# A change to a kernel

A Trainium2 kernel in raw Bass. Each change is traced through the code before it is run; then its result is given, and at the end why.

## The inputs

From the reference program:

~~~python
kernel_name = 'mk_early_fusion_d1_tok_img1024_r4_b0065a'
~~~

The reference program's inputs, by name, type and shape:

~~~text
x: float32 [16, 3, 112, 112]
txt: float32 [16, 32, 256]
L0_tok_Wp: float32 [768, 256]
L0_tok_bp: float32 [256]
L0_tok_ln1_g: float32 [768]
L0_tok_ln1_b: float32 [768]
L0_tok_ln2_g: float32 [256]
L0_tok_ln2_b: float32 [256]
L0_attn_qkv_w: float32 [3072, 256]
L0_attn_out_w: float32 [256, 1024]
L0_attn_bias_p: float32 [16, 1, 1]
L0_attn_bias_a: float32 [16, 1, 1]
L0_attn_rope_freqs: float32 [32]
L0_ffn_w_gate: float32 [768, 256]
L0_ffn_w_up: float32 [768, 256]
L0_ffn_w_down: float32 [256, 768]
~~~

## The kernel

This version passes the check below. Parts that the changes do not touch are left out, as marked.

~~~python
from contextlib import ExitStack
import numpy as np
import concourse.bass as bass
from concourse import mybir
F32 = mybir.dt.float32
F32R = mybir.dt.float32r
I32 = mybir.dt.int32
ACT = mybir.ActivationFunctionType
ALU = mybir.AluOpType
AXX = mybir.AxisListType.X
P = 128
BATCHES, CHANNELS, IMG, PATCH = 16, 3, 112, 16
SIDE = IMG // PATCH
IMG_TOK = SIDE * SIDE
TXT_TOK = 32
TOK = IMG_TOK + TXT_TOK
FEAT = PATCH * PATCH * CHANNELS
FEAT_T = FEAT // P
DM = 256
DM_T = DM // P
HEADS, HD = 16, 64
HALF = HD // 2
INNER = HEADS * HD
INNER_T = INNER // P
FFN = 768
FFN_T = FFN // P
GROUP = 4
GROUPS = BATCHES // GROUP
GTOK = GROUP * TOK
UNITS = 4
UHEADS = HEADS // UNITS
STEPS = 2 * UNITS
ITEMS = 8
TOK_TILES = BATCHES // 2
SEAT = 64
TILE_ROWS = SEAT + IMG_TOK
QBLOCK = 32
QT = 2 * FFN_T
QPART = (QT * DM + DM_T * FFN) // GROUPS
EPS = 1e-5
SCORE_SCALE = 1.0 / float(np.sqrt(HD))
WPART = DM_T * 3 * INNER // (TOK_TILES // 2)
WMAX = 7.0
ACTMAX = 32767.0
SIGLEVELS = 65536.0
TINY = 1e-12
RINT = 12582912.0
AO_SLOTS = {1: 0, 2: 2}
X2_SLOTS = (3, 4)
X_SLOTS = (4, 5)
EARLY_SLOT, LATE_SLOT = 0, 2
EARLY_FILLS = 4
PI = 3.1415925
TWO_PI = 2.0 * float(np.pi)
PI_A = 6.28125
PI_B = float(np.float32(np.round((TWO_PI - PI_A) * 2.0**21) / 2.0**21))
PI_C = float(np.float32(TWO_PI - PI_A - PI_B))
BANK_S = 0
BANK_PT = 2
BANK_O = 4
BANK_PJ = 6
def build(nc, patches, txt, wp, cols, rows, wqkv, wo, wgu, wdn, out):
    ctx = ExitStack()
    with ctx:
        def sb(name, shape, dt=F32, where=ctx):
            return where.enter_context(nc.sbuf_tensor(name, shape, dt))
# ... lines 67 to 113 left out
        xh = sb("xh", [P, DM_T, GTOK], F32R, att)
        xl = sb("xl", [P, DM_T, GTOK], F32R, att)
        xn = sb("xn", [P, GROUP, DM], where=att)
# ... lines 117 to 152 left out
        fx.close()
        fo_h = sb("fo_h", [P, GROUPS, FFN_T * GTOK], F32R)
        gate_i, up_i, sig_i, x_i = (t[:, :, :].bitcast(I32) for t in (gate, up, sig, ffn_x))
        ps = ctx.enter_context(nc.psum_tensor("ps", [P, 8, 512], F32))
        names = (
# ... lines 158 to 160 left out
            "tables_ready high_ready low_ready wo_ready vstep prologue_v prologue_a "
            "ln_stats ln_rstd x_normed x_transposed xh_ready xl_ready proj_done roped swapped0 swapped1 "
            "qk_ready v_ready scores_done biased maxed exped p_transposed pt_ready pv_done "
            "o_summed o_normed o_transposed oth_ready otl_ready ao_done h_added ln2_stats ln2_rstd x2_normed "
            "x2_transposed x2_copied xmax_ready q_max q_scaled q_rounded q_done "
            "fw_transposed fw_high fw_low max_ready max_shared scales_ready fx_high fx_rounded fx_ready gu_done gu_maxed "
# ... lines 167 to 169 left out
        S = {n: ctx.enter_context(nc.semaphore(n)) for n in names}
        patches_in = [ctx.enter_context(nc.semaphore(f"patches_in{t}")) for t in range(TOK_TILES)]
        block = ctx.enter_context(nc.Block())
        PER = dict(
            ln_stats=2 * GROUP + 1, ln_rstd=1, x_normed=GROUP, x_transposed=1, xh_ready=1, xl_ready=1,
            proj_done=UNITS * ITEMS, roped=UNITS * UHEADS, swapped0=UNITS // 2 * 64, swapped1=UNITS // 2 * 64,
            qk_ready=UNITS * UHEADS, v_ready=UNITS * GROUP, scores_done=STEPS, biased=STEPS, maxed=STEPS,
            exped=STEPS, p_transposed=2 * STEPS, pt_ready=2 * STEPS, pv_done=2 * STEPS,
            o_summed=2 * STEPS, o_normed=2 * STEPS, o_transposed=2 * STEPS, oth_ready=2 * STEPS,
            otl_ready=2 * STEPS, ao_done=GROUP, h_added=GROUP, ln2_stats=2 * GROUP + 1, ln2_rstd=1,
            x2_normed=GROUP, x2_transposed=1, x2_copied=1, xmax_ready=1, q_max=3, q_scaled=1, q_rounded=2, q_done=1,
            down_done=DM_T, yt_ready=DM_T,
            tok_normed=2, tok_transposed=2, tok_evac=2, tok_product=2, tok_y=2, tok_stats2=2)
        SEEDS = dict(tok_transposed=2, tok_product=2, tok_evac=2, tok_y=2, biased=1, exped=2, p_transposed=4,
                     pt_ready=2, pv_done=6, o_transposed=2, otl_ready=2, qk_ready=8,
                     scores_done=4, yt_ready=DM_T, g2_ready=2, swapped0=16, swapped1=16, x2_copied=1, ao_done=4, gu_copied=2, yt_transposed=1,
                     y_added=1)
        def at(i, name, n):
            return i * PER.get(name, 1) + (SEEDS.get(name, 0) + n)
        def turns(eng, turn):
            turn(-1, False, False, True)
            turn(0, True, False, True)
            with eng.Fori(1, GROUPS - 1, 1) as g:
                turn(g, True, True, True)
            turn(GROUPS - 1, True, True, False)
            turn(GROUPS, False, True, False)
        def has(n, now, prev):
            return (now if n >= 0 else prev) and n < STEPS
        def items_of(n, half, now, nxt):
            unit = n // 2 + 1
            if not (nxt if unit == UNITS else now):
                return []
            first = 4 * (n % 2) + 2 * half
            return [(unit, first), (unit, first + 1)]
        def tenants(n, now, prev, nxt):
            qa, qb = items_of(n, 0, now, nxt), items_of(n, 1, now, nxt)
            out = [("item", u, k) for u, k in qa]
            if n in AO_SLOTS and prev:
                out.append(("ao", AO_SLOTS[n], 0))
            out += [("item", u, k) for u, k in qb]
            if n in AO_SLOTS and prev:
                out.append(("ao", AO_SLOTS[n] + 1, 0))
            return out
        def item_bank(u, k):
            n = 2 * (u - 1) + k // UHEADS
            return BANK_PJ + (k + (n in AO_SLOTS and k % UHEADS >= 2)) % 2
        def ao_bank(j):
            return BANK_PJ + j % 2
        def steps_view(ap, cols):
            return ap.rearrange("p (j x) -> p j x", j=cols)
        def o_t_view(jj):
            return ps[:, BANK_O + jj, OT_AT:OT_AT + 2 * TOK].rearrange("p (c x) -> p c x", c=2)
        def o_rows(n):
            u = n % STEPS // 2
            return slice(2 * u, 2 * u + 2)
        def fill_view(r):
            return ps[:, r % 4, :]
        def weight_fill(gu, dn, r):
            if r < 2 * QT // 4:
                c, q = r // (QT // 4), r % (QT // 4)
                return gu[:, c, 512 * q:512 * q + 512]
            m = 2 * (r - 2 * QT // 4)
            return dn[:, m:m + 2, :].rearrange("p m d -> p (m d)")
        def of(g):
            return slice(g * GTOK, (g + 1) * GTOK)
        def flat(t):
            return t[:, :, :].rearrange("p c d -> p (c d)")
        def q_blocks(g):
            return wq[:, bass.ts(g, QPART)].rearrange("p (b i) -> p b i", i=QBLOCK)
        def by_block(ap):
            return ap[:, :].unsqueeze(2).broadcast_to([P, QPART // QBLOCK, QBLOCK])
        def over(ap, n, rows=slice(0, P)):
            return ap[rows, :].unsqueeze(1).broadcast_to([rows.stop - rows.start, n, DM])
        @block.sync
        def _(sp):
# ... lines 245 to 255 left out
            sp.wait_ge(S["prologue_a"], 1)
            def turn(g, now, prev, nxt):
                for n in range(0, STEPS, 2):
                    for u, _ in items_of(n, 0, now, nxt)[:1]:
                        swapped = f"swapped{u % 2}"
                        sp.wait_ge(S["roped"], at(g, "roped", UHEADS * (u + 1)))
                        sp.wait_ge(S["qk_ready"], at(g, "qk_ready", UHEADS * (u - 1)))
                        for q in range(4):
                            sp.dma_start(rsx[32 * q:32 * q + 32, u % 2], rs[32 * (q ^ 1):32 * (q ^ 1) + 32, u % 2]) \
                                .then_inc(S[swapped], 16)
# ... lines 266 to 272 left out
        def _(pool):
# ... lines 274 to 290 left out
            def turn(g, now, prev, nxt):
                def carry(n):
                    nc.gpsimd.tensor_tensor(idle[:, n:n + 1], neg_half[:, 0:1], neg_half[:, 0:1], ALU.mult)
                def root(of, rooted, group, m, r):
                    pool.wait_ge(S[of], at(group, of, PER[of]))
                    nc.gpsimd.tensor_tensor(r[0:TOK, :], m[0:TOK, :, 1], neg_half[0:TOK, 0:GROUP], ALU.pow) \
                        .then_inc(S[rooted], 1)
                for n in range(STEPS):
                    if n == X2_SLOTS[0] and prev:
                        root("ln2_stats", "ln2_rstd", g - 1, mv_f, rstd_f)
                    if n == X_SLOTS[0] and nxt:
                        root("ln_stats", "ln_rstd", g + 1, mv, rstd)
                    for u, k in items_of(n, 1, now, nxt)[1:]:
                        if k < UHEADS:
                            swapped = f"swapped{u % 2}"
                            pool.wait_ge(S[swapped], at(g, swapped, 64 * (u // 2 + 1)))
                            for i in range(UHEADS):
                                nc.gpsimd.tensor_tensor(qk[:, u % 2, i, :], qk[:, u % 2, i, :], rsx[:, u % 2, i, :],
                                                        ALU.add).then_inc(S["qk_ready"], 1)
                    if n == 1 and now:
                        pool.wait_ge(S["q_max"], at(g, "q_max", 3))
                        carry(0)
                        nc.gpsimd.tensor_tensor(q_blocks(g), q_blocks(g), by_block(qinv), ALU.mult) \
                            .then_inc(S["q_scaled"], 1)
                    if n == 3 and now:
                        pool.wait_ge(S["q_rounded"], at(g, "q_rounded", 2))
                        carry(1)
# ... lines 318 to 320 left out
            def share_max(n):
                pool.wait_ge(S["max_ready"], n + 1)
                nc.gpsimd.partition_all_reduce(gall[:, n:n + 1], gred[:, n:n + 1], P, bass.bass_isa.ReduceOp.max) \
                    .then_inc(S["max_shared"], 1)
            def to_integers(dst, src, factor):
                return nc.gpsimd.tensor_scalar(dst, src, factor, 0.0, ALU.mult, ALU.add)
            share_max(0)
            pool.wait_ge(S["scales_ready"], 1)
# ... lines 329 to 332 left out
            def round_gate(g):
                to_integers(gate_i[:, g, :], gate[:, g, :], scal[:, K_GATE:K_GATE + 1]).then_inc(S["gate_rounded"], 1)
# ... lines 335 to 354 left out
        def _(act):
# ... lines 356 to 370 left out
            with nc.scalar.Fori(0, TOK_TILES // 2, 1) as i:
                for t in range(2):
                    act.wait_ge(S["tok_transposed"], at(i, "tok_transposed", t + 1))
                    act.wait_ge(S["tok_product"], at(i, "tok_product", t - 1))
                    nc.scalar.activation(xnt[:, t, 0:4, :], ps[:, 2 * t, 0:4 * P].rearrange("p (c x) -> p c x", c=4),
                                         ACT.Copy)
                    nc.scalar.activation(xnt[:, t, 4:6, :],
                                         ps[:, 2 * t + 1, 0:2 * P].rearrange("p (c x) -> p c x", c=2), ACT.Copy) \
                        .then_inc(S["tok_evac"], 1)
                nc.scalar.activation(flat(wqkv_h)[:, bass.ts(i, WPART)], wraw[:, bass.ts(i, WPART)], ACT.Copy) \
                    .then_inc(S["high_ready"], 1)
                for t in range(2):
                    act.wait_ge(S["tok_product"], at(i, "tok_product", t + 1))
                    nc.scalar.activation(ytok[:, 2 * i + t, :], ps[:, 4 + t, 0:DM], ACT.Copy).then_inc(S["tok_y"], 1)
            act.wait_ge(S["low_ready"], TOK_TILES // 2)
            act.dma_start(wraw[:, 0:INNER_T * DM].rearrange("p (c d) -> p c d", c=INNER_T),
                          wo.rearrange("(c p) d -> p c d", p=P)).then_inc(S["wo_in"], 16)
            act.wait_ge(S["wo_in"], 16)
            nc.scalar.activation(flat(wo_h), wraw[:, 0:INNER_T * DM], ACT.Copy).then_inc(S["wo_ready"], 1)
            act.wait_ge(S["prologue_v"], 1)
            nc.scalar.activation(scal[:, 15:16], ones[:, 0:1], ACT.Copy).then_inc(S["prologue_a"], 1)
            def high_weights(fills):
                for r in fills:
                    act.wait_ge(S["fw_transposed"], r + 1)
                    nc.scalar.activation(weight_fill(wgu_h, wdn_h, r), fill_view(r), ACT.Copy) \
                        .then_inc(S["fw_high"], 1)
            def turn(g, now, prev, nxt):
                def v_item(u, k):
                    j = k - UHEADS
                    act.wait_ge(S["proj_done"], at(g, "proj_done", ITEMS * u + k + 1))
                    act.wait_ge(S["pv_done"], at(g, "pv_done", 4 * (u - 1)))
                    nc.scalar.activation(v[0:TOK, u % 2, j, :, 0:HD],
                                         ps[0:TOK, item_bank(u, k), 0:UHEADS * HD].rearrange("p (h d) -> p h d", h=UHEADS),
                                         ACT.Copy).then_inc(S["v_ready"], 1)
                def o_high(n):
                    for jj in range(2):
                        j = 2 * (n % 2) + jj
                        act.wait_ge(S["o_transposed"], at(g, "o_transposed", 2 * n + jj + 1))
                        if n % STEPS < 2:
                            act.wait_ge(S["ao_done"], at(g, "ao_done", j + 1 - GROUP))
                        nc.scalar.activation(oth[:, o_rows(n), j * TOK:(j + 1) * TOK],
                                             o_t_view(jj), ACT.Copy).then_inc(S["oth_ready"], 1)
                def p_evac(n):
                    for jj in range(2):
                        act.wait_ge(S["p_transposed"], at(g, "p_transposed", 2 * n + jj + 1))
                        act.wait_ge(S["pv_done"], at(g, "pv_done", 2 * n + jj - 1))
                        nc.scalar.activation(pt[0:TOK, jj, :, :],
                                             ps[0:TOK, BANK_PT + jj, 0:UHEADS * TOK].rearrange("p (h x) -> p h x", h=UHEADS),
                                             ACT.Copy).then_inc(S["pt_ready"], 1)
                def exps(n):
                    act.wait_ge(S["maxed"], at(g, "maxed", n + 1))
                    act.wait_ge(S["p_transposed"], at(g, "p_transposed", 2 * (n - 1)))
                    for i in range(2 * UHEADS):
                        last = nc.scalar.activation(pr[0:TOK, n % 2, i, :], s[0:TOK, n % 2, i, :], ACT.Exp,
                                                    bias=nmax[0:TOK, n % 2, i:i + 1], scale=1.0)
                    last.then_inc(S["exped"], 1)
                for n in range(STEPS):
                    if has(n - 2, now, prev):
                        o_high(n - 2)
                    for u, k in items_of(n, 0, now, nxt):
                        if k >= UHEADS:
                            v_item(u, k)
                    if has(n - 1, now, prev):
                        p_evac(n - 1)
                    for u, k in items_of(n, 1, now, nxt):
                        if k >= UHEADS:
                            v_item(u, k)
                    if has(n, now, prev):
                        exps(n)
                    if n == EARLY_SLOT and not now and prev:
                        high_weights(range(EARLY_FILLS))
                    if n == LATE_SLOT and not now and prev:
                        high_weights(range(EARLY_FILLS, WFILLS - 1))
                    if n == X2_SLOTS[1] and prev:
                        act.wait_ge(S["x2_transposed"], at(g - 1, "x2_transposed", 1))
                        nc.scalar.activation(ffn_x[:, :, bass.ts(g - 1, GTOK)], ps[:, BANK_PJ:BANK_PJ + 2, 0:GTOK],
                                             ACT.Copy).then_inc(S["x2_copied"], 1)
                    if n == X_SLOTS[1] and nxt:
                        act.wait_ge(S["x_transposed"], at(g + 1, "x_transposed", 1))
                        nc.scalar.activation(xh[:, :, :], ps[:, BANK_PJ:BANK_PJ + 2, 0:GTOK], ACT.Copy) \
                            .then_inc(S["xh_ready"], 1)
            turns(act, turn)
            high_weights(range(WFILLS - 1, WFILLS))
            act.wait_ge(S["scales_ready"], 1)
            for g in range(GROUPS):
                nc.scalar.activation(fxh[:, :, of(g)], ffn_x[:, :, of(g)], ACT.Copy, scale=scal[:, I_X:I_X + 1]) \
                    .then_inc(S["fx_high"], 1)
            def gu_copy(which, g, half):
                dst = (gate, up)[which][:, g, half * (FFN_T // 2) * GTOK:(half + 1) * (FFN_T // 2) * GTOK]
                act.wait_ge(S["gu_maxed"], 2 * g + (2 * GROUPS * which + half + 1))
                nc.scalar.activation(dst.rearrange("p (m x) -> p m x", m=FFN_T // 2),
                                     ps[:, 3 * half:3 * half + 3, 0:GTOK], ACT.Copy).then_inc(S["gu_copied"], 1)
            with nc.scalar.Fori(0, GROUPS, 1) as g:
                gu_copy(0, g, 0)
# ... lines 465 to 467 left out
            for g in range(GROUPS):
# ... lines 469 to 473 left out
                gu_copy(1, g, 1)
            nc.scalar.activation(scal[:, 15:16], ones[:, 0:1], ACT.Copy, scale=scal[:, S_GATE:S_GATE + 1])
            act.wait_ge(S["scales_ready"], 4)
            with nc.scalar.Fori(0, GROUPS, 1) as g:
                nc.scalar.activation(gate_i[:, g, :], gate[:, g, :], ACT.Copy, scale=scal[:, K_G2:K_G2 + 1]) \
                    .then_inc(S["g2_rounded"], 1)
            act.wait_ge(S["scales_ready"], 5)
            for g in range(GROUPS):
                nc.scalar.activation(fo_h[:, g, :], gate[:, g, :], ACT.Copy, scale=scal[:, K_O:K_O + 1]) \
                    .then_inc(S["o_high"], 1)
            with nc.scalar.Fori(0, GROUPS, 1) as g:
# ... lines 485 to 490 left out
        def _(pe):
            def mm(o, lhsT, rhs, start=True, stop=True):
                return nc.tensor.matmul(o, lhsT, rhs, start=start, stop=stop)
            def three_pass(o, parts, first=True):
                n = 0
                for lh, ll, rh, rl in parts:
                    for a, b in ((lh, rl), (ll, rh), (lh, rh)):
                        n += 1
                        last = mm(o, a, b, start=(n == 1), stop=(n == 3 * len(parts)))
                return last
# ... lines 501 to 524 left out
            def fill_weights(fills):
                pe.wait_ge(S["q_done"], GROUPS)
                for r in fills:
                    if r >= 4:
                        pe.wait_ge(S["fw_low"], r - 3)
                    for i in range(4):
                        if r < 2 * QT // 4:
                            c, t = r // (QT // 4), 4 * (r % (QT // 4)) + i
                            src = wq_gu[:, t, c * P:(c + 1) * P]
                        else:
                            m = 2 * (r - 2 * QT // 4) + i // 2
                            src = wq_dn[:, i % 2, m * P:(m + 1) * P]
                        last = nc.tensor.transpose(ps[:, r % 4, i * P:(i + 1) * P], src, ident[:, :])
                    last.then_inc(S["fw_transposed"], 1)
            def turn(g, now, prev, nxt):
                def freed(tenant):
                    what, a, k = tenant
                    if what == "ao":
                        pe.wait_ge(S["h_added"], at(g, "h_added", a + 1 - GROUP))
                    elif k < UHEADS:
                        pe.wait_ge(S["roped"], at(g, "roped", UHEADS * a + k + 1))
                    else:
                        pe.wait_ge(S["v_ready"], at(g, "v_ready", GROUP * a + k - UHEADS + 1))
                def item(u, k):
                    if k < UHEADS:
                        col = (k // 2) * INNER + (2 * (u % UNITS) + k % 2) * P
                        last = three_pass(ps[:, item_bank(u, k), 0:GTOK], [
                            (wqkv_h[:, c, col:col + P], wqkv_l[:, c, col:col + P], xh[:, c, :], xl[:, c, :])
                            for c in range(DM_T)])
                    else:
                        j = k - UHEADS
                        t0, col = j * TOK, 2 * INNER + u % UNITS * UHEADS * HD
                        last = three_pass(ps[0:TOK, item_bank(u, k), 0:UHEADS * HD], [
                            (xh[:, c, t0:t0 + TOK], xl[:, c, t0:t0 + TOK],
                             wqkv_h[:, c, col:col + UHEADS * HD], wqkv_l[:, c, col:col + UHEADS * HD])
                            for c in range(DM_T)])
                    last.then_inc(S["proj_done"], 1)
                def scores(n):
                    u = n // 2
                    pe.wait_ge(S["qk_ready"], at(g, "qk_ready", UHEADS * (u + 1)))
                    pe.wait_ge(S["biased"], at(g, "biased", n))
                    for jj in range(2):
                        t0 = (2 * (n % 2) + jj) * TOK
                        for pair in range(2):
                            for e in range(2):
                                rows = slice(HD * e, HD * e + HD)
                                c0 = (2 * jj + pair) * TOK
                                last = mm(ps[0:TOK, BANK_S + e, c0:c0 + TOK], qk[rows, u % 2, pair, t0:t0 + TOK],
                                          qk[rows, u % 2, 2 + pair, t0:t0 + TOK])
                    last.then_inc(S["scores_done"], 1)
                def p_transpose(n):
                    pe.wait_ge(S["exped"], at(g, "exped", n + 1))
                    for jj in range(2):
                        pe.wait_ge(S["pt_ready"], at(g, "pt_ready", 2 * n + jj - 1))
                        for hh in range(UHEADS):
                            i = 4 * (hh % 2) + 2 * jj + hh // 2
                            last = nc.tensor.transpose(ps[0:TOK, BANK_PT + jj, hh * TOK:(hh + 1) * TOK],
                                                       pr[0:TOK, n % 2, i, :], ident[0:TOK, 0:TOK])
                        last.then_inc(S["p_transposed"], 1)
                def values(n):
                    u = n // 2
                    pe.wait_ge(S["v_ready"], at(g, "v_ready", GROUP * (u + 1)))
                    for jj in range(2):
                        j = 2 * (n % 2) + jj
                        pe.wait_ge(S["pt_ready"], at(g, "pt_ready", 2 * n + jj + 1))
                        pe.wait_ge(S["otl_ready"], at(g, "otl_ready", 2 * n + jj - 1))
                        for hh in range(UHEADS):
                            last = mm(ps[0:TOK, BANK_O + jj, hh * (HD + 1):(hh + 1) * (HD + 1)], pt[0:TOK, jj, hh, :],
                                      v[0:TOK, u % 2, j, hh, :])
                        last.then_inc(S["pv_done"], 1)
                def o_transpose(n):
                    for jj in range(2):
                        pe.wait_ge(S["o_normed"], at(g, "o_normed", 2 * n + jj + 1))
                        for c in range(2):
                            o = ps[:, BANK_O + jj, OT_AT + c * TOK:OT_AT + (c + 1) * TOK]
                            last = nc.tensor.transpose(o, on[0:TOK, jj, c * P:(c + 1) * P], ident[0:TOK, 0:TOK])
                        last.then_inc(S["o_transposed"], 1)
                def transpose_group(src, ready, group):
                    for j in range(GROUP):
                        pe.wait_ge(S[ready], at(group, ready, j + 1))
                        for c in range(DM_T):
                            last = nc.tensor.transpose(ps[:, BANK_PJ + c, j * TOK:(j + 1) * TOK],
                                                       src[0:TOK, j, c * P:(c + 1) * P], ident[0:TOK, 0:TOK])
                    return last
                def output_projection(j):
                    t0 = j * TOK
                    pe.wait_ge(S["otl_ready"], at(g - 1, "otl_ready", 2 * (STEPS - 2) + j + 1))
                    three_pass(ps[0:TOK, ao_bank(j), 0:DM], [
                        (oth[:, c, t0:t0 + TOK], otl[:, c, t0:t0 + TOK], wo_h[:, c, :], wo_l[:, c, :])
                        for c in range(INNER_T)]).then_inc(S["ao_done"], 1)
                held = {}
                if now:
                    held = {item_bank(0, k): ("item", 0, k) for k in (ITEMS - 2, ITEMS - 1)}
                def take(tenant):
                    what, a, k = tenant
                    b = ao_bank(a) if what == "ao" else item_bank(a, k)
                    if b in held:
                        freed(held[b])
                    held[b] = tenant
                    output_projection(a) if what == "ao" else item(a, k)
                for n in range(STEPS):
                    line = tenants(n, now, prev, nxt)
                    half = len(line) // 2
                    if has(n, now, prev):
                        scores(n)
                    if has(n - 2, now, prev):
                        o_transpose(n - 2)
                    for tenant in line[:half]:
                        take(tenant)
                    if has(n - 1, now, prev):
                        p_transpose(n - 1)
                    for tenant in line[half:]:
                        take(tenant)
                    if has(n - 1, now, prev):
                        values(n - 1)
                    if n == EARLY_SLOT and not now and prev:
                        fill_weights(range(EARLY_FILLS))
                    if n == LATE_SLOT and not now and prev:
                        fill_weights(range(EARLY_FILLS, WFILLS - 1))
                    if n == X2_SLOTS[1] and prev:
                        for b in held:
                            freed(held[b])
                        transpose_group(xn2, "x2_normed", g - 1).then_inc(S["x2_transposed"], 1)
                        held = {}
                        pe.wait_ge(S["x2_copied"], at(g - 1, "x2_copied", 1))
                    if n == X_SLOTS[1] and nxt:
                        for b in held:
                            freed(held[b])
                        transpose_group(xn, "x_normed", g + 1).then_inc(S["x_transposed"], 1)
                        held = {}
                        pe.wait_ge(S["xl_ready"], at(g + 1, "xl_ready", 1))
            turns(pe, turn)
            fill_weights(range(WFILLS - 1, WFILLS))
            pe.wait_ge(S["fw_low"], WFILLS)
            for which in range(2):
                with nc.tensor.Fori(0, GROUPS, 1) as g:
                    if which == 0:
                        pe.wait_ge(S["fx_ready"], g + 1)
                    for half in range(2):
                        pe.wait_ge(S["gu_copied"], 2 * g + (2 * GROUPS * which + half - 1 + SEEDS["gu_copied"]))
                        for b in range(3):
                            col = (which * FFN_T + 3 * half + b) * P
                            last = three_pass(ps[:, 3 * half + b, 0:GTOK], [
                                (wgu_h[:, c, col:col + P], wgu_l[:, c, col:col + P],
                                 fxh[:, c, bass.ts(g, GTOK)], fxl[:, c, bass.ts(g, GTOK)]) for c in range(DM_T)])
                        last.then_inc(S["gu_done"], 1)
            with nc.tensor.Fori(0, GROUPS, 1) as g:
                pe.wait_ge(S["fo_ready"], g + 1)
                for mo in range(DM_T):
                    pe.wait_ge(S["yt_ready"], at(g, "yt_ready", mo + 1 - DM_T))
                    three_pass(ps[:, mo, 0:GTOK], [
                        (wdn_h[:, m, mo * P:(mo + 1) * P], wdn_l[:, m, mo * P:(mo + 1) * P],
                         fo_h[:, g, m * GTOK:(m + 1) * GTOK], fo_l[:, g, m * GTOK:(m + 1) * GTOK])
                        for m in range(FFN_T)]).then_inc(S["down_done"], 1)
                pe.wait_ge(S["y_added"], at(g, "y_added", 0))
# ... lines 680 to 687 left out
        def _(dve):
            V = nc.vector
            count = [0]
            def link(ins):
                count[0] += 1
                ins.then_inc(S["vstep"], 1)
                dve.wait_ge(S["vstep"], count[0])
# ... lines 695 to 721 left out
            for t in range(TOK_TILES):
                dve.wait_ge(patches_in[t], 16 * (2 if t < TOK_TILES - 1 else 3))
                for c in range(2):
                    last = V.bn_stats(stat1[:, t, c, :], xin[:, t, c * FEAT // 2:(c + 1) * FEAT // 2])
# ... lines 726 to 737 left out
            with V.Fori(0, TOK_TILES // 2, 1) as i:
                for t in range(2):
                    dve.wait_ge(S["tok_transposed"], at(i, "tok_transposed", t - 1))
                    V.tensor_scalar(xnorm[:, t, :], xin[:, 2 * i + t, :], mv1[:, 2 * i + t, 0:1],
                                    rstd1[:, bass.ds(2 * i + t, 1)], ALU.subtract, ALU.mult).then_inc(S["tok_normed"], 1)
                dve.wait_ge(S["high_ready"], i + 1)
                V.tensor_tensor(flat(wqkv_l)[:, bass.ts(i, WPART)], wraw[:, bass.ts(i, WPART)],
# ... lines 745 to 776 left out
            def low_weights(fills):
                for r in fills:
                    dve.wait_ge(S["fw_high"], r + 1)
                    V.tensor_tensor(weight_fill(wgu_l, wdn_l, r), fill_view(r),
                                    weight_fill(wgu_h, wdn_h, r).bitcast(F32), ALU.subtract).then_inc(S["fw_low"], 1)
            def turn(g, now, prev, nxt):
                def statistics(group, st, m, stats):
                    for j in range(GROUP):
                        V.bn_stats(st[0:TOK, j, :], h[0:TOK, GROUP * group + j, :]).then_inc(S[stats], 1)
                    dve.wait_ge(S[stats], at(group, stats, GROUP))
                    V.memset(scal[:, 14:15], 0.0)
                    for j in range(GROUP):
                        V.bn_aggr(m[0:TOK, j, :], st[0:TOK, j, :]).then_inc(S[stats], 1)
                    dve.wait_ge(S[stats], at(group, stats, 2 * GROUP))
                    V.tensor_scalar(m[0:TOK, :, 1], m[0:TOK, :, 1], EPS, None, ALU.add).then_inc(S[stats], 1)
                def norm(group, m, r, dst, rooted, normed):
                    dve.wait_ge(S[rooted], at(group, rooted, 1))
                    for j in range(GROUP):
                        V.tensor_scalar(dst[0:TOK, j, :], h[0:TOK, GROUP * group + j, :], m[0:TOK, j, 0:1],
                                        r[0:TOK, j:j + 1], ALU.subtract, ALU.mult).then_inc(S[normed], 1)
                def rope(u, k):
                    dve.wait_ge(S["proj_done"], at(g, "proj_done", ITEMS * u + k + 1))
                    swapped = f"swapped{u % 2}"
                    if k == 0:
                        dve.wait_ge(S[swapped], at(g, swapped, 64 * (u // 2)))
                        dve.wait_ge(S["scores_done"], at(g, "scores_done", 2 * (u - 1)))
                    src = steps_view(ps[:, item_bank(u, k), 0:GTOK], GROUP)
                    for table, dst in ((rope_s, rs), (rope_c, qk)):
                        t = table[:, k // 2, :].unsqueeze(1).broadcast_to([P, GROUP, TOK])
                        last = V.tensor_tensor(steps_view(dst[:, u % 2, k, :], GROUP), src, t, ALU.mult)
                    last.then_inc(S["roped"], 1)
                def bias_and_max(n):
                    dve.wait_ge(S["scores_done"], at(g, "scores_done", n + 1))
                    dve.wait_ge(S["exped"], at(g, "exped", n - 1))
                    u = n // 2
                    kb = kbias[0:TOK, UHEADS * u:UHEADS * (u + 1), :].rearrange("p (e q) x -> p e (q x)", e=2)
                    V.tensor_tensor(s[0:TOK, n % 2, :, :].rearrange("p (e j q) x -> p e j (q x)", e=2, j=2),
                                    ps[0:TOK, BANK_S:BANK_S + 2, 0:UHEADS * TOK].rearrange("p e (j x) -> p e j x", j=2),
                                    kb.unsqueeze(2).broadcast_to([TOK, 2, 2, 2 * TOK]), ALU.add) \
                        .then_inc(S["biased"], 1)
                    dve.wait_ge(S["biased"], at(g, "biased", n + 1))
                    V.tensor_reduce(nmax[0:TOK, n % 2, :], s[0:TOK, n % 2, :, :], axis=AXX, op=ALU.max, negate=True) \
                        .then_inc(S["maxed"], 1)
                def o_low(n):
                    for jj in range(2):
                        j = 2 * (n % 2) + jj
                        dve.wait_ge(S["oth_ready"], at(g, "oth_ready", 2 * n + jj + 1))
                        at_ = (slice(None), o_rows(n), slice(j * TOK, (j + 1) * TOK))
                        V.tensor_tensor(otl[at_], o_t_view(jj), oth[at_].bitcast(F32), ALU.subtract) \
                            .then_inc(S["otl_ready"], 1)
                def normalise(n):
                    for jj in range(2):
                        dve.wait_ge(S["pv_done"], at(g, "pv_done", 2 * n + jj + 1))
                        o = ps[0:TOK, BANK_O + jj, 0:UHEADS * (HD + 1)].rearrange("p (h x) -> p h x", h=UHEADS)
                        V.reciprocal(rsum[0:TOK, jj, :], o[:, :, HD]).then_inc(S["o_summed"], 1)
                        dve.wait_ge(S["o_summed"], at(g, "o_summed", 2 * n + jj + 1))
                        dve.wait_ge(S["o_transposed"], at(g, "o_transposed", 2 * n + jj - 1))
                        V.tensor_tensor(on[0:TOK, jj, :].rearrange("p (h x) -> p h x", h=UHEADS), o[:, :, 0:HD],
                                        rsum[0:TOK, jj, :].unsqueeze(2).broadcast_to([TOK, UHEADS, HD]), ALU.mult) \
                            .then_inc(S["o_normed"], 1)
                def residual(j):
                    b = GROUP * (g - 1) + j
                    dve.wait_ge(S["ao_done"], at(g - 1, "ao_done", j + 1))
                    V.tensor_tensor(h[0:TOK, b, :], h[0:TOK, b, :], ps[0:TOK, ao_bank(j), 0:DM], ALU.add) \
                        .then_inc(S["h_added"], 1)
                for n in range(STEPS):
                    if has(n, now, prev):
                        bias_and_max(n)
                    if has(n - 2, now, prev):
                        o_low(n - 2)
                    for u, k in items_of(n, 0, now, nxt):
                        if k < UHEADS:
                            rope(u, k)
                    if n in AO_SLOTS and prev:
                        residual(AO_SLOTS[n])
                    for u, k in items_of(n, 1, now, nxt):
                        if k < UHEADS:
                            rope(u, k)
                    if n in AO_SLOTS and prev:
                        residual(AO_SLOTS[n] + 1)
                    if has(n - 1, now, prev):
                        normalise(n - 1)
                    if n == EARLY_SLOT and not now and prev:
                        low_weights(range(EARLY_FILLS))
                    if n == X2_SLOTS[0] and prev:
                        dve.wait_ge(S["h_added"], at(g - 1, "h_added", GROUP))
                        V.memset(scal[:, 13:14], 0.0)
                        statistics(g - 1, stat_f, mv_f, "ln2_stats")
                    if n == X_SLOTS[0] - 1 and nxt:
                        statistics(g + 1, stat, mv, "ln_stats")
                    if n == X2_SLOTS[1] and prev:
                        norm(g - 1, mv_f, rstd_f, xn2, "ln2_rstd", "x2_normed")
                        dve.wait_ge(S["x2_normed"], at(g - 1, "x2_normed", GROUP))
                        V.tensor_reduce(xmax[0:TOK, bass.ds(g - 1, 1)], xn2[0:TOK, :, :].rearrange("p j d -> p (j d)"),
                                        axis=AXX, op=ALU.max, apply_absolute_value=True).then_inc(S["xmax_ready"], 1)
                    if n == X_SLOTS[0] and nxt:
                        norm(g + 1, mv, rstd, xn, "ln_rstd", "x_normed")
                    if n == X_SLOTS[1] and nxt:
                        dve.wait_ge(S["xh_ready"], at(g + 1, "xh_ready", 1))
                        V.tensor_tensor(xl[:, :, :], ps[:, BANK_PJ:BANK_PJ + 2, 0:GTOK], xh[:, :, :].bitcast(F32),
                                        ALU.subtract).then_inc(S["xl_ready"], 1)
                    if n == 1 and now:
                        V.tensor_reduce(qmax[:, :], q_blocks(g), axis=AXX, op=ALU.max, apply_absolute_value=True) \
                            .then_inc(S["q_max"], 1)
                        dve.wait_ge(S["q_max"], at(g, "q_max", 1))
                        V.tensor_scalar(qmax[:, :], qmax[:, :], 1.0 / WMAX, TINY, ALU.mult, ALU.max) \
                            .then_inc(S["q_max"], 1)
                        dve.wait_ge(S["q_max"], at(g, "q_max", 2))
                        V.reciprocal(qinv[:, :], qmax[:, :]).then_inc(S["q_max"], 1)
                    if n == 3 and now:
                        part = wq[:, bass.ts(g, QPART)]
                        dve.wait_ge(S["q_scaled"], at(g, "q_scaled", 1))
                        V.tensor_scalar(part, part, RINT, RINT, ALU.add, ALU.subtract).then_inc(S["q_rounded"], 1)
                        dve.wait_ge(S["q_rounded"], at(g, "q_rounded", 1))
                        V.tensor_scalar(part, part, WMAX, -WMAX - 1.0, ALU.min, ALU.max).then_inc(S["q_rounded"], 1)
            turns(dve, turn)
            def col(n):
                return scal[:, n:n + 1]
            def scale_of(n, unit, s_, k_):
                dve.wait_ge(S["max_shared"], n + 1)
                if unit is None:
                    link(V.tensor_scalar(col(s_), gall[:, n:n + 1], 1.0 / ACTMAX, TINY, ALU.mult, ALU.max))
                    V.reciprocal(col(k_), col(s_)).then_inc(S["scales_ready"], 1)
                else:
                    link(V.tensor_scalar(col(s_), gall[:, n:n + 1], col(unit), 1.0 / ACTMAX, ALU.mult, ALU.mult))
                    link(V.tensor_scalar(col(s_), col(s_), TINY, None, ALU.max))
                    link(V.reciprocal(col(SCRATCH), col(s_)))
                    V.tensor_scalar(col(k_), col(SCRATCH), col(unit), None, ALU.mult).then_inc(S["scales_ready"], 1)
            dve.wait_ge(S["xmax_ready"], GROUPS)
            V.tensor_reduce(gred[:, 0:1], xmax[:, :], axis=AXX, op=ALU.max).then_inc(S["max_ready"], 1)
# ... lines 907 to 909 left out
            for g in range(GROUPS):
                dve.wait_ge(S["fx_rounded"], g + 1)
                V.tensor_tensor(fxl[:, :, of(g)], x_i[:, :, of(g)], fxh[:, :, of(g)].bitcast(F32), ALU.subtract) \
                    .then_inc(S["fx_ready"], 1)
            def gu_max(which, g, half):
                dve.wait_ge(S["gu_done"], 2 * g + (2 * GROUPS * which + half + 1))
                V.tensor_reduce(maxes[:, which, bass.ds(2 * g + half, 1)], ps[:, 3 * half:3 * half + 3, 0:GTOK],
                                axis=mybir.AxisListType.XY, op=ALU.max, apply_absolute_value=True) \
                    .then_inc(S["gu_maxed"], 1)
            def all_max(n, cols):
                V.tensor_reduce(gred[:, n:n + 1], maxes[:, n - 1, 0:cols], axis=AXX, op=ALU.max) \
                    .then_inc(S["max_ready"], 1)
# ... lines 922 to 927 left out
            def gated(g):
                dve.wait_ge(S["sig_rounded"], g + 1)
                V.scalar_tensor_tensor(out=gate[:, g, :], in0=sig_i[:, bass.ds(g % 2, 1), :], scalar=SIGLEVELS - 1.0,
                                       in1=gate_i[:, g, :], op0=ALU.min, op1=ALU.mult).then_inc(S["g2_ready"], 1)
                dve.wait_ge(S["g2_ready"], at(g, "g2_ready", 1))
                V.tensor_reduce(maxes[:, 2, bass.ds(g, 1)], gate[:, g, :], axis=AXX, op=ALU.max,
                                apply_absolute_value=True).then_inc(S["g2_maxed"], 1)
# ... lines 935 to 969 left out
SMALLS = 2
OT_AT = 264
WFILLS = 2 * QT // 4 + FFN_T // 2
def kernel(x, txt, L0_tok_Wp, L0_tok_bp, L0_tok_ln1_g, L0_tok_ln1_b, L0_tok_ln2_g, L0_tok_ln2_b, L0_attn_qkv_w,
# ... lines 974 to 977 left out
    def lay(a, *shape):
        return np.ascontiguousarray(np.asarray(a).reshape(shape))
    patches = np.asarray(x).reshape(BATCHES, CHANNELS, SIDE, PATCH, SIDE, PATCH).transpose(0, 2, 4, 3, 5, 1)
    def by_unit(a):
        return lay(np.asarray(a).reshape(UNITS, 2, 2).transpose(0, 2, 1), 1, HEADS)
    arrays = dict(
# ... lines 984 to 986 left out
        cols=np.concatenate([lay(L0_tok_ln1_g, FEAT_T, P).T, lay(L0_tok_ln1_b, FEAT_T, P).T,
                             np.tile(lay(L0_attn_rope_freqs, HALF, 1), (P // HALF, 1))], axis=1),
# ... lines 989 to 997 left out
    args = [nc.dram_tensor(name, a.shape, mybir.dt.from_np(a.dtype), kind="ExternalInput").ap()
            for name, a in arrays.items()]
    args.append(nc.dram_tensor("out", (BATCHES, TOK, DM), F32, kind="ExternalOutput").ap())
# ... lines 1001 to 1004 left out
~~~

## The check

Each version is built for the chip and then run in the instruction-level simulator with its race detector on. The run must end, and the outputs must be finite and agree with the reference within bounds. A version can fail by a data race, a semaphore race, a deadlock, NaN or inf, wrong values, a read of memory that it has not written, or a refusal by the build. The simulator fills memory that was never written with NaN and refuses most reads of bytes that still belong to an earlier tile.

## Change 1, to the kernel above

~~~diff
--- before.py
+++ after.py
@@ -181,7 +181,7 @@
             down_done=DM_T, yt_ready=DM_T,
             tok_normed=2, tok_transposed=2, tok_evac=2, tok_product=2, tok_y=2, tok_stats2=2)
         SEEDS = dict(tok_transposed=2, tok_product=2, tok_evac=2, tok_y=2, biased=1, exped=2, p_transposed=4,
-                     pt_ready=2, pv_done=6, o_transposed=2, otl_ready=2, qk_ready=8,
+                     pt_ready=2, pv_done=8, o_transposed=2, otl_ready=2, qk_ready=8,
                      scores_done=4, yt_ready=DM_T, g2_ready=2, swapped0=16, swapped1=16, x2_copied=1, ao_done=4, gu_copied=2, yt_transposed=1,
                      y_added=1)
         def at(i, name, n):
@@ -196,11 +196,11 @@
         def has(n, now, prev):
             return (now if n >= 0 else prev) and n < STEPS
         def items_of(n, half, now, nxt):
-            unit = n // 2 + 1
-            if not (nxt if unit == UNITS else now):
+            unit, pair = divmod(2 * n + half + 1, ITEMS // 2)
+            unit += 1
+            if not (nxt if unit >= UNITS else now):
                 return []
-            first = 4 * (n % 2) + 2 * half
-            return [(unit, first), (unit, first + 1)]
+            return [(unit, 2 * pair), (unit, 2 * pair + 1)]
         def tenants(n, now, prev, nxt):
             qa, qb = items_of(n, 0, now, nxt), items_of(n, 1, now, nxt)
             out = [("item", u, k) for u, k in qa]
@@ -211,8 +211,8 @@
                 out.append(("ao", AO_SLOTS[n] + 1, 0))
             return out
         def item_bank(u, k):
-            n = 2 * (u - 1) + k // UHEADS
-            return BANK_PJ + (k + (n in AO_SLOTS and k % UHEADS >= 2)) % 2
+            n, half = divmod(ITEMS // 2 * (u - 1) - 1 + k // 2, 2)
+            return BANK_PJ + (k + (n in AO_SLOTS and half == 1)) % 2
         def ao_bank(j):
             return BANK_PJ + j % 2
         def steps_view(ap, cols):
@@ -300,8 +300,8 @@
                         root("ln2_stats", "ln2_rstd", g - 1, mv_f, rstd_f)
                     if n == X_SLOTS[0] and nxt:
                         root("ln_stats", "ln_rstd", g + 1, mv, rstd)
-                    for u, k in items_of(n, 1, now, nxt)[1:]:
-                        if k < UHEADS:
+                    if n % 2 == 0:
+                        for u, _ in items_of(n, 0, now, nxt)[:1]:
                             swapped = f"swapped{u % 2}"
                             pool.wait_ge(S[swapped], at(g, swapped, 64 * (u // 2 + 1)))
                             for i in range(UHEADS):
@@ -398,7 +398,7 @@
                 def v_item(u, k):
                     j = k - UHEADS
                     act.wait_ge(S["proj_done"], at(g, "proj_done", ITEMS * u + k + 1))
-                    act.wait_ge(S["pv_done"], at(g, "pv_done", 4 * (u - 1)))
+                    act.wait_ge(S["pv_done"], at(g, "pv_done", 4 * (u - 1) - (2 if j < 2 else 0)))
                     nc.scalar.activation(v[0:TOK, u % 2, j, :, 0:HD],
                                          ps[0:TOK, item_bank(u, k), 0:UHEADS * HD].rearrange("p (h d) -> p h d", h=UHEADS),
                                          ACT.Copy).then_inc(S["v_ready"], 1)
@@ -430,6 +430,10 @@
                     for u, k in items_of(n, 0, now, nxt):
                         if k >= UHEADS:
                             v_item(u, k)
+                    if n == X_SLOTS[1] and nxt:
+                        act.wait_ge(S["x_transposed"], at(g + 1, "x_transposed", 1))
+                        nc.scalar.activation(xh[:, :, :], ps[:, BANK_PJ:BANK_PJ + 2, 0:GTOK], ACT.Copy) \
+                            .then_inc(S["xh_ready"], 1)
                     if has(n - 1, now, prev):
                         p_evac(n - 1)
                     for u, k in items_of(n, 1, now, nxt):
@@ -445,10 +449,6 @@
                         act.wait_ge(S["x2_transposed"], at(g - 1, "x2_transposed", 1))
                         nc.scalar.activation(ffn_x[:, :, bass.ts(g - 1, GTOK)], ps[:, BANK_PJ:BANK_PJ + 2, 0:GTOK],
                                              ACT.Copy).then_inc(S["x2_copied"], 1)
-                    if n == X_SLOTS[1] and nxt:
-                        act.wait_ge(S["x_transposed"], at(g + 1, "x_transposed", 1))
-                        nc.scalar.activation(xh[:, :, :], ps[:, BANK_PJ:BANK_PJ + 2, 0:GTOK], ACT.Copy) \
-                            .then_inc(S["xh_ready"], 1)
             turns(act, turn)
             high_weights(range(WFILLS - 1, WFILLS))
             act.wait_ge(S["scales_ready"], 1)
@@ -614,7 +614,7 @@
                         for c in range(INNER_T)]).then_inc(S["ao_done"], 1)
                 held = {}
                 if now:
-                    held = {item_bank(0, k): ("item", 0, k) for k in (ITEMS - 2, ITEMS - 1)}
+                    held = {item_bank(1, k): ("item", 1, k) for k in (0, 1)}
                 def take(tenant):
                     what, a, k = tenant
                     b = ao_bank(a) if what == "ao" else item_bank(a, k)
@@ -631,11 +631,21 @@
                         o_transpose(n - 2)
                     for tenant in line[:half]:
                         take(tenant)
+                    if n == X_SLOTS[1] and nxt:
+                        for b in held:
+                            freed(held[b])
+                        transpose_group(xn, "x_normed", g + 1).then_inc(S["x_transposed"], 1)
+                        held = {}
                     if has(n - 1, now, prev):
                         p_transpose(n - 1)
+                    if n == X_SLOTS[1]:
+                        if has(n - 1, now, prev):
+                            values(n - 1)
+                        if nxt:
+                            pe.wait_ge(S["xl_ready"], at(g + 1, "xl_ready", 1))
                     for tenant in line[half:]:
                         take(tenant)
-                    if has(n - 1, now, prev):
+                    if has(n - 1, now, prev) and n != X_SLOTS[1]:
                         values(n - 1)
                     if n == EARLY_SLOT and not now and prev:
                         fill_weights(range(EARLY_FILLS))
@@ -647,12 +657,6 @@
                         transpose_group(xn2, "x2_normed", g - 1).then_inc(S["x2_transposed"], 1)
                         held = {}
                         pe.wait_ge(S["x2_copied"], at(g - 1, "x2_copied", 1))
-                    if n == X_SLOTS[1] and nxt:
-                        for b in held:
-                            freed(held[b])
-                        transpose_group(xn, "x_normed", g + 1).then_inc(S["x_transposed"], 1)
-                        held = {}
-                        pe.wait_ge(S["xl_ready"], at(g + 1, "xl_ready", 1))
             turns(pe, turn)
             fill_weights(range(WFILLS - 1, WFILLS))
             pe.wait_ge(S["fw_low"], WFILLS)
@@ -849,12 +853,18 @@
                             rope(u, k)
                     if n in AO_SLOTS and prev:
                         residual(AO_SLOTS[n])
+                    if n == X_SLOTS[1] and nxt:
+                        dve.wait_ge(S["xh_ready"], at(g + 1, "xh_ready", 1))
+                        V.tensor_tensor(xl[:, :, :], ps[:, BANK_PJ:BANK_PJ + 2, 0:GTOK], xh[:, :, :].bitcast(F32),
+                                        ALU.subtract).then_inc(S["xl_ready"], 1)
+                    if n == X_SLOTS[1] and has(n - 1, now, prev):
+                        normalise(n - 1)
                     for u, k in items_of(n, 1, now, nxt):
                         if k < UHEADS:
                             rope(u, k)
                     if n in AO_SLOTS and prev:
                         residual(AO_SLOTS[n] + 1)
-                    if has(n - 1, now, prev):
+                    if has(n - 1, now, prev) and n != X_SLOTS[1]:
                         normalise(n - 1)
                     if n == EARLY_SLOT and not now and prev:
                         low_weights(range(EARLY_FILLS))
@@ -871,10 +881,6 @@
                                         axis=AXX, op=ALU.max, apply_absolute_value=True).then_inc(S["xmax_ready"], 1)
                     if n == X_SLOTS[0] and nxt:
                         norm(g + 1, mv, rstd, xn, "ln_rstd", "x_normed")
-                    if n == X_SLOTS[1] and nxt:
-                        dve.wait_ge(S["xh_ready"], at(g + 1, "xh_ready", 1))
-                        V.tensor_tensor(xl[:, :, :], ps[:, BANK_PJ:BANK_PJ + 2, 0:GTOK], xh[:, :, :].bitcast(F32),
-                                        ALU.subtract).then_inc(S["xl_ready"], 1)
                     if n == 1 and now:
                         V.tensor_reduce(qmax[:, :], q_blocks(g), axis=AXX, op=ALU.max, apply_absolute_value=True) \
                             .then_inc(S["q_max"], 1)
~~~

### Trace

1. Hunks in order.
 - `SEEDS`: pv_done 6 becomes 8.
 - `items_of`: schedule moved one half-slot earlier, so pair 0 of a unit runs in the preceding slot's second half; units up to 5 occur.
 - `item_bank`: inverse of the new schedule; PSUM banks 6 and 7.
 - gpsimd: the rope add into qk moves to even n, first half, waiting on swapped0/1.
 - act `v_item`: the pv_done wait is 2 lower for j < 2.
 - act: the xh copy (banks 6, 7 into xh) moves between the halves of n = 5.
 - pe `held`: starts from items (1,0), (1,1).
 - pe turn: the xn transpose, and at n = 5 `values(n - 1)` and the xl_ready wait, move between the line's halves; the old block goes.
 - dve: the xl subtraction and, at n = 5, `normalise` move between the halves; the old block goes.

2. Schedule by hand, with index 2n + half + 1.
 - n=0: unit 1 k 2,3, then 4,5. n=1: unit 1 k 6,7, then unit 2 k 0,1. n=5: unit 3 k 6,7, then unit 4 k 0,1. n=6: unit 4 k 2,3, then 4,5. n=7: unit 4 k 6,7, then unit 5 k 0,1.
 - Unit 5 of turn g is unit 1 of turn g+1. Its proj_done target g·32+40+k+1 equals (g+1)·32+8+k+1. Weights use `u % UNITS` = 1 and buffers use `u % 2` = 1, both consistent.
 - In turn -1 (now False, nxt True) the first targets are -32+32+1 = 1 upward. The numbering closes.

3. Banks. `item_bank(2,0)` gives divmod(3,2) = (1,1), flipped to bank 7; (2,1) goes to 6. With prev, n=1 runs (1,6)→6, (1,7)→7, ao0→6, (2,0)→7, (2,1)→6, ao1→7. n=2 runs 6, 7, ao2→6, 7, 6, ao3→7. It alternates, and `held` inserts `freed` before each reuse. `item_bank(1,0)` has n=-1, which is not in `AO_SLOTS`, matching (5,0) at n=7. Closed.

4. pv_done seed. The lowest target is in turn -1, u=4: -16 + 8 + 4·3 - 2 = 2 for j < 2, and 4 for j ≥ 2. With the seed at 8 and no values run in turn -1, both pass. In general v slot u%2 was last read by unit u-2, whose values are steps 2(u-2) and 2(u-2)+1, with local counts up to 4(u-1). For j = 0,1 only step 2(u-2) matters, ending at 4(u-2)+2 = 4(u-1)-2. That is the reduced target. The initial increments themselves are in omitted lines.

5. gpsimd. At even n the unit is u = n//2+1, whose pair 1 is in the first half. roped of k 0..3 completes there, the sync engine then moves the halves, and the add waits `64 * (u // 2 + 1)`. The sync loop still picks n even and the unit from `items_of(n, 0...)`, so both run once per unit. In the last turn n=6 yields nothing on both. Closed.

6. Does the PE split at `half = len(line) // 2` coincide with the halves used by act and dve? In a full turn n=5 has four items; line[:2] is (3,6),(3,7) and line[2:] is (4,0),(4,1). That agrees. The schedule can now give one half and not the other at n=5, since unit 3 needs `now` and unit 4 needs `nxt`.

7. Turn -1, n=5, by hand. `items_of(5, 0)` is unit 3 and `now` is False: empty. `items_of(5, 1)` is unit 4 and nxt is True: (4,0),(4,1). No ao, so line has length 2 and half = 1. PE therefore does `take(("item", 4, 0))` before the transpose.
 - `item(4,0)` reads xh and xl, whose first write is the act copy behind x_transposed. The removed order had `pe.wait_ge(S["xl_ready"], ...)` ahead of any unit 4 item. The read takes whatever those bytes hold.
 - `held` is now {6: (4,0)}. PE then enters the transpose block, and `freed` waits roped at(-1, "roped", 17) = -16+17 = 1, as roped has no seed.
 - dve at n=5: with no first-half items, it reaches `dve.wait_ge(S["xh_ready"], at(g + 1, "xh_ready", 1))`, target 1, before `rope(4,0)`.
 - act gives xh_ready only after `act.wait_ge(S["x_transposed"], ...)`, target 1.
 - PE gives x_transposed only after roped ≥ 1.
 The cycle is PE → roped (dve) → xh_ready (act) → x_transposed (PE). Each wait sits in its own engine's instruction stream, ahead of the increment that would release the next. x_normed does not enter: dve emitted it in slot 4.

8. Could roped be 1 already? Its only printed increment is `last.then_inc(S["roped"], 1)` inside `rope`, and `SEEDS` has no entry for it. No earlier slot of turn -1 has an item, because units 1 to 3 need `now`. Nothing else satisfies it.

9. Turn GROUPS-1 = 3 (now True, nxt False), n=5: line is (3,6),(3,7), so half = 1. PE takes (3,6), runs p_transpose(4), then `values(4)`, which waits pt_ready 2·4+1 local. act at n=5 runs `v_item(3,6)` and `v_item(3,7)` before `p_evac(4)`. `v_item(3,7)` waits on proj_done of (3,7), which PE issues only after values(4). pt_ready's seed of 2 is counted in `at`, so it gives no slack. This is a second, independent cycle, reached only if the first were absent.

10. Does the early read in step 7 stop the run first? Whether the bytes of xh and xl carry never-written NaN or prologue data that shared the space depends on the allocations in lines 67 to 113 and 117 to 152, left out. The prologue_v / prologue_a handshake before the turns would suit space taken over from the prologue, but that is not settled here. Order with the later write is not in question: act writes xh only after PE's x_transposed, which follows the item in the same stream, and the Trainium skill states that matmuls start and complete in program order.

11. Weighing. The cycle in turn -1 holds on every schedule and does not depend on data. The unwritten read of xh/xl precedes it in PE order and could be reported instead if those bytes are untouched. A final hang follows from printed lines alone, so the forecast is a deadlock in the first turn at n=5, with an uninitialised read as the lesser alternative.

Verdict before the run: it deadlocks (chance of passing: 2 in 100).

### Result

The version read memory that it had not written, or went out of bounds.

~~~text
RuntimeError: Attempt to read data for sbuf tensor xl (id: 46) accessed memory that's potentially conflicting with
  - xin (line 66, 
~~~

## Trying a fix

Step 7 found this: in turn -1 `half` is 1, so PE takes (4,0) early. `three_pass` reads `xl` first, in bytes the message, cut at "(line 66,", assigns to `xin`. PE must split at the first half's own tenants; this also mends step 9.

~~~diff
--- before.py
+++ after.py
@@ -625,5 +625,5 @@
                 for n in range(STEPS):
                     line = tenants(n, now, prev, nxt)
-                    half = len(line) // 2
+                    half = len(items_of(n, 0, now, nxt)) + int(n in AO_SLOTS and prev)
                     if has(n, now, prev):
                         scores(n)
~~~

In turn -1 the first part is empty at n=5, so PE transposes xn and waits `xl_ready` before (4,0). In turn 3 both (3,6) and (3,7) precede `values(4)`. Where both halves are full, or only the two ao tenants remain, the count is unchanged. The moved schedule has not run beyond turn -1, and the `pv_done` seed rests partly on left-out lines; recounted waits close, so a pass is likely. Chance of passing: 88 in 100.

The patched version passed the check.

The pass confirms the recomputed split and the moved schedule in every turn under the simulator; the patched version was not run on a chip. The patch cures the fault at the split and keeps the half-slot move. One edit serves both turn -1 and turn 3; no run tested the two apart. The split restates the rule by which `tenants` builds its halves, so a change to one must follow in the other.

## Why change 1 failed

The deciding rule, refusal of a read of bytes that belong to an earlier tile, comes from the check and the message. Before the change `items_of` gave both halves of a slot or neither, so `len(line) // 2` was the true split, and the old block's `xl_ready` wait at the end of n = 5 stood ahead of every unit 4 item. A chip would be harmed as well: by the printed waits, PE would wait for `roped`, dve for `xh_ready`, and act for `x_transposed`, which PE signals only after its own wait. That was not run.

The trace in hindsight. Steps 7 and 8 found the lines and a genuine cycle; step 11 ranked it wrongly. "A final hang follows from printed lines alone" was set above a read that step 11 itself places earlier in PE order. Step 10 left that read open on the unseen allocations. The only printed write of `xl` lies behind `xh_ready`, hence behind PE's own later transpose. Under the stated check, a read of unwritten memory is a listed failure, and most reads of bytes that still belong to an earlier tile, this matmul's read of `xl` among them, are refused at the read itself, unless a left-out line wrote `xl`. Step 7's "The read takes whatever those bytes hold" passed over that refusal. Step 7 also gives the act copy as the first write of both `xh` and `xl`; that copy writes only `xh`, and dve's subtraction writes `xl`.

Step 9's cycle in turn 3 holds on recount: (3,7) falls behind `values(4)`, which waits for `p_evac(4)`, behind `v_item(3, 7)`. The patched version counts both items into the first half and so removes it. Step 6's warning about one-sided halves was right. Step 1's "moves to even n" for gpsimd is a slip without effect: the old test `k < UHEADS` on the second item of the second half also held at even n only.

To carry over. When a change can leave the two parts of a slot unequal, check every place that splits a list by its length, above all in the first and last trips. If misplaced work reads a buffer before its producer and also closes a wait cycle, the read is met first where it stands ahead of that engine's own wait in the cycle, and the check can then fail it before the hang.
